# A change to a kernel

A Trainium2 kernel in Tile. Each change is traced through the code before it is run; then its result is given, and at the end why.

## The kernel

This version passes the check below.

~~~python
from contextlib import ExitStack
from functools import partial
import concourse.bass as bass
import concourse.tile as tile
from concourse import mybir
from concourse.masks import make_identity
from concourse._compat import with_exitstack
F32 = mybir.dt.float32
BF16 = mybir.dt.bfloat16
FP8 = mybir.dt.float8e4
I32 = mybir.dt.int32
U32 = mybir.dt.uint32
AF = mybir.ActivationFunctionType
ALU = mybir.AluOpType
AX = mybir.AxisListType
PSUM = bass.MemoryType.PSUM
DRAM = bass.MemoryType.DRAM
P = 128
MAGIC = 12582912.0
LN_EPS = 1e-5
Q_EPS = 1e-8
R127 = 1.0 / 127.0
R448 = 1.0 / 448.0
F8_MAX = 240.0
UNIT = 1.0 / (F8_MAX / 2) ** 2
class InOrder:
    def __init__(self, tc, engine):
        self.tc, self.engine = tc, engine
    def __getattr__(self, name):
        method = getattr(self.engine, name)
        def issue(*args, **kwargs):
            return self.tc.keep_in_program_order(method(*args, **kwargs))
        return issue
@with_exitstack
def tile_flamingo_block(
    ctx: ExitStack,
    tc: tile.TileContext,
    x: bass.AP,
    cond: bass.AP,
    mask: bass.AP,
    g_xattn: bass.AP,
    g_ffn: bass.AP,
    wq: bass.AP,
    bq: bass.AP,
    wk: bass.AP,
    bk: bass.AP,
    wv: bass.AP,
    bv: bass.AP,
    wo: bass.AP,
    bo: bass.AP,
    w_gate: bass.AP,
    w_up: bass.AP,
    w_down: bass.AP,
    up_idx: bass.AP,
    down_idx: bass.AP,
    out: bass.AP,
):
    nc = tc.nc
    B, S, C = x.shape
    L = cond.shape[1]
    I = w_gate.shape[0]
    H = 16
    D = C // H
    KC = C // P
    IC = I // P
    TPB = S // P
    LC = L // P
    NT = B * TPB
    HPC = P // D
    NP = H // 2
    PPC = HPC // 2
    ISD = float(1.0 / (D ** 0.5))
    ICH = [(s, min(512, I - s)) for s in range(0, I, 512)]
    xf = x.rearrange("b s c -> (b s) c")
    of = out.rearrange("b s c -> (b s) c")
    const = ctx.enter_context(tc.tile_pool(name="const", bufs=1))
    dram = ctx.enter_context(tc.tile_pool(name="dram", bufs=1, space=DRAM))
    def ctile(shape, name, dt=F32):
        return const.tile(shape, dt, tag=name, name=name)
    x_sb = ctile([P, NT, C], "x_sb")
    def load_x(b):
        nc.sync.dma_start(
            x_sb[:, b * TPB : (b + 1) * TPB, :], x[b].rearrange("(t p) c -> p t c", p=P)
        )
    gate = ctile([P, 2], "gate")
    nc.scalar.dma_start(gate[:, 0:1], g_xattn.partition_broadcast(P))
    nc.scalar.dma_start(gate[:, 1:2], g_ffn.partition_broadcast(P))
    d_i = ctile([P, IC], "d_i", I32)
    nc.scalar.dma_start(d_i, down_idx.rearrange("(k p) -> p k", p=P))
    u_i = ctile([P, KC], "u_i", I32)
    nc.scalar.dma_start(u_i, up_idx.rearrange("(k p) -> p k", p=P))
    bq_c = ctile([P, KC], "bq_c")
    nc.scalar.dma_start(bq_c, bq.rearrange("(k p) -> p k", p=P))
    bk_c = ctile([P, KC], "bk_c")
    nc.scalar.dma_start(bk_c, bk.rearrange("(k p) -> p k", p=P))
    bv_b = ctile([P, C], "bv_b")
    nc.scalar.dma_start(bv_b, bv.partition_broadcast(P))
    bo_b = ctile([P, C], "bo_b")
    nc.scalar.dma_start(bo_b, bo.partition_broadcast(P))
    ident = ctile([P, P], "ident")
    make_identity(nc, ident)
    ident_b = ctile([P, P], "ident_b", BF16)
    nc.vector.tensor_copy(ident_b, ident)
    zeros = ctile([P, IC], "zeros", BF16)
    nc.vector.memset(zeros, 0.0)
    one_b = ctile([P, 1], "one_b", BF16)
    nc.vector.memset(one_b, 1.0)
    dd_i = ctile([P, IC], "dd_i", I32)
    for k in range(IC):
        nc.gpsimd.indirect_dma_start(
            out=dd_i[:, k : k + 1],
            out_offset=None,
            in_=down_idx.rearrange("(r e) -> r e", e=1),
            in_offset=bass.IndirectOffsetOnAxis(ap=d_i[:, k : k + 1].bitcast(U32), axis=0),
        )
    wT = {n: ctile([P, KC, I], f"{n}T", BF16) for n in ("gate", "up")}
    wdT = ctile([P, IC, C], "wdT", BF16)
    s_w = {n: ctile([P, IC], f"s_{n}") for n in ("gate", "up")}
    s_d = ctile([P, KC], "s_d")
    mu_b = ctile([P, C], "mu_b")
    md_b = ctile([P, I], "md_b", BF16)
    mx2 = ctile([P, NT], "mx2")
    var2 = ctile([P, NT], "var2")
    scr_w = {
        n: dram.tile([C, I], BF16, tag=f"scr_{n}", name=f"scr_{n}") for n in ("gate", "up")
    }
    scr_d = dram.tile([I, C], BF16, tag="scr_d", name="scr_d")
    held_d = [dram.tile([I, 1], BF16, tag=f"held{k}", name=f"held{k}") for k in range(IC)]
    scr_x = [dram.tile([C, S], BF16, tag=f"scr_x{b}", name=f"scr_x{b}") for b in range(B)]
    def fp8_grid(rp, src, rs, dst, n, name, v_bufs=3):
        v = rp.tile([P, n], F32, tag="r_v", name=f"v_{name}", bufs=v_bufs)
        nc.scalar.activation(v, src, AF.Identity, scale=rs)
        a = rp.tile([P, n], FP8, tag="r_a", name=f"a_{name}")
        nc.scalar.activation(a, v, AF.Abs, scale=0.5, saturate=False)
        q = rp.tile([P, n], FP8, tag="r_q", name=f"q_{name}")
        nc.vector.tensor_scalar(q, v, F8_MAX, -F8_MAX, ALU.min, ALU.max, saturate=False)
        nc.vector.scalar_tensor_tensor(dst, a, F8_MAX / 2, q, ALU.max, ALU.mult)
    def scale_of(pool, mx, s, name):
        nc.vector.tensor_scalar(s, mx, R448, None, ALU.mult)
        rs = pool.tile([P, s.shape[-1]], F32, tag="rs", name=f"rs_{name}")
        nc.vector.reciprocal(rs, s)
        return rs
    def int8_scale(pool, mx, s, name):
        nc.vector.tensor_scalar(s, mx, R127, Q_EPS, ALU.mult, ALU.max)
        rs = pool.tile([P, s.shape[-1]], F32, tag="rs8", name=f"rs8_{name}")
        nc.vector.reciprocal(rs, s)
        return rs
    def absmax(dst, src):
        nc.vector.tensor_reduce(dst, src, AX.X, ALU.max, apply_absolute_value=True)
    wp = ctx.enter_context(tc.tile_pool(name="wp", bufs=1))
    rp = ctx.enter_context(tc.tile_pool(name="rp", bufs=2))
    tl = ctx.enter_context(tc.tile_pool(name="tl", bufs=2))
    sm = ctx.enter_context(tc.tile_pool(name="sm", bufs=4))
    ps_h = ctx.enter_context(tc.tile_pool(name="ps_h", bufs=2, space=PSUM))
    ps_m = ctx.enter_context(tc.tile_pool(name="ps_m", bufs=4, space=PSUM))
    scales = {}
    def two_banks(name):
        return ps_h.tile([P, 2, 512], F32, tag="h", name=name)
    def bank(name, dt=F32):
        n = 512 if dt == F32 else 1024
        return ps_m.tile([P, n], dt, tag="m", name=name)
    with ExitStack() as actx:
        ld = actx.enter_context(tc.tile_pool(name="ld", bufs=2))
        kv = actx.enter_context(tc.tile_pool(name="kv", bufs=2))
        at = actx.enter_context(tc.tile_pool(name="at", bufs=2))
        one = actx.enter_context(tc.tile_pool(name="one", bufs=1))
        mv1 = wp.tile([P, NT, 2], F32, tag="mv1", name="mv1")
        rstd1, nmean1, sx, rsx, qa, qb = (
            wp.tile([P, NT], F32, tag=n, name=n)
            for n in ("rstd1", "nmean1", "sx", "rsx", "qa", "qb")
        )
        def norm_stats(t):
            st = sm.tile([P, 6], F32, tag="st", name=f"st1_{t}")
            nc.vector.bn_stats(st, x_sb[:, t, :])
            nc.vector.bn_aggr(mv1[:, t, :], st)
        def norm_rstd(t0, t1):
            ts = slice(t0, t1)
            nc.vector.tensor_scalar(rstd1[:, ts], mv1[:, ts, 1], LN_EPS, None, ALU.add)
            nc.scalar.activation(rstd1[:, ts], rstd1[:, ts], AF.Sqrt)
            nc.vector.reciprocal(rstd1[:, ts], rstd1[:, ts])
            nc.vector.tensor_scalar(nmean1[:, ts], mv1[:, ts, 0], -1.0, None, ALU.mult)
        def norm_max(t):
            xc = rp.tile([P, C], F32, tag="r_v", name=f"xc_{t}", bufs=3)
            nc.scalar.activation(xc, x_sb[:, t, :], AF.Identity, bias=nmean1[:, t : t + 1])
            absmax(sx[:, t : t + 1], xc)
        def norm_scales(t0, t1):
            ts = slice(t0, t1)
            nc.vector.tensor_tensor(sx[:, ts], sx[:, ts], rstd1[:, ts], ALU.mult)
            nc.vector.tensor_scalar(sx[:, ts], sx[:, ts], R127, Q_EPS, ALU.mult, ALU.max)
            nc.vector.reciprocal(rsx[:, ts], sx[:, ts])
            nc.vector.tensor_tensor(qa[:, ts], rsx[:, ts], rstd1[:, ts], ALU.mult)
            nc.vector.tensor_tensor(qb[:, ts], qa[:, ts], nmean1[:, ts], ALU.mult)
        def norm_steps(t0, t1):
            steps = [partial(norm_stats, t) for t in range(t0, t1)]
            steps += [partial(norm_rstd, t0, t1)]
            steps += [partial(norm_max, t) for t in range(t0, t1)]
            return steps + [partial(norm_scales, t0, t1)]
        wT8 = {}
        s8 = {}
        for n, w in (("q", wq), ("o", wo)):
            wT8[n] = wp.tile([P, KC, C], BF16, tag=f"w{n}T", name=f"w{n}T")
            s8[n] = wp.tile([P, KC], F32, tag=f"s_{n}", name=f"s_{n}")
        wTf = {n: wp.tile([P, KC, C], F32, tag=f"w{n}T", name=f"w{n}T") for n in ("k", "v")}
        def load_halves(n, w, tag):
            halves = []
            for i in range(2):
                wr = tl.tile([P, 2, C], F32, tag=tag, name=f"wr_{n}{i}")
                nc.sync.dma_start(
                    wr, w[i * 2 * P : (i + 1) * 2 * P, :].rearrange("(k p) c -> p k c", p=P)
                )
                halves.append(wr)
            return [halves[k // 2][:, k % 2, :] for k in range(KC)]
        def prep_fp32(n, rows):
            for k in range(KC):
                wr = rows[k]
                pt = bank(f"pt_{n}{k}")
                for cc in range(KC):
                    nc.tensor.transpose(
                        pt[:, cc * P : (cc + 1) * P], wr[:, cc * P : (cc + 1) * P], ident
                    )
                nc.scalar.copy(
                    wTf[n][:, :, k * P : (k + 1) * P], pt.rearrange("p (c o) -> p c o", o=P)
                )
        def round_int8(src, rs, dst, name):
            w = rp.tile([P, C], F32, tag="r_v", name=f"ri_{name}", bufs=3)
            nc.vector.tensor_scalar(w, src, rs, MAGIC, ALU.mult, ALU.add)
            nc.vector.tensor_scalar(dst, w, -MAGIC, None, ALU.add)
        def transpose_bf16(src, dst, n, name):
            pt = bank(f"tb_{name}", BF16)
            for k in range(n):
                nc.tensor.transpose(
                    pt[:, k * P : (k + 1) * P], src[:, k * P : (k + 1) * P], ident_b
                )
            nc.any.tensor_copy(dst, pt[:, : n * P].rearrange("p (k o) -> p k o", o=P))
        def load_rows(n, w, tag, bufs):
            tiles = []
            for k in range(KC):
                wr = at.tile([P, C], F32, tag=tag, name=f"wr_{n}{k}", bufs=bufs)
                nc.sync.dma_start(wr, w[k * P : (k + 1) * P, :])
                tiles.append(wr)
            return tiles
        def prep_int8(n, tiles):
            for k, wr in enumerate(tiles):
                sk = s8[n][:, k : k + 1]
                absmax(sk, wr)
                rs = int8_scale(sm, sk, sk, f"w{n}{k}")
                qw = tl.tile([P, C], BF16, tag="q8", name=f"qw_{n}{k}", bufs=4)
                round_int8(wr, rs, qw, f"w{n}{k}")
                transpose_bf16(qw, wT8[n][:, :, k * P : (k + 1) * P], KC, f"w{n}{k}")
        def row_bcast(dst, cols, name):
            n = cols.shape[-1]
            for k0 in range(0, n, 4):
                m = min(4, n - k0)
                pb = bank(f"rb_{name}{k0}")
                for k in range(m):
                    nc.tensor.matmul(
                        pb[:, k * P : (k + 1) * P],
                        cols[:, k0 + k : k0 + k + 1].to_broadcast([P, P]),
                        ident,
                        start=True,
                        stop=True,
                    )
                nc.vector.tensor_copy(dst[:, k0 * P : (k0 + m) * P], pb[:, : m * P])
        def held_up():
            iota = tl.tile([P, C], F32, tag="xm", name="iota", bufs=1)
            nc.gpsimd.iota(
                iota, [[1, C]], base=0, channel_multiplier=0, allow_small_or_imprecise_dtypes=True
            )
            u_f = sm.tile([P, KC], F32, tag="u_f", name="u_f", bufs=1)
            nc.vector.tensor_copy(u_f, u_i)
            pc = bank("count_u")
            for k in range(KC):
                oh = tl.tile([P, C], BF16, tag="q8", name=f"oh_{k}", bufs=4)
                nc.vector.tensor_scalar(oh, iota, u_f[:, k : k + 1], None, ALU.is_equal)
                nc.tensor.matmul(
                    pc, one_b.to_broadcast([P, P]), oh, start=(k == 0), stop=(k == KC - 1)
                )
            nc.vector.tensor_scalar(mu_b, pc, 1.0, None, ALU.min)
        def mark_down(k):
            nc.gpsimd.indirect_dma_start(
                out=held_d[k][:, :],
                out_offset=bass.IndirectOffsetOnAxis(ap=d_i[:, k : k + 1].bitcast(U32), axis=0),
                in_=one_b,
                in_offset=None,
            )
        def held_down():
            rows = one.tile([P, I], BF16, tag="wd", name="held_rows")
            for k in range(IC):
                nc.sync.dma_start(rows[k : k + 1, :], held_d[k].rearrange("c e -> e c"))
            for s0, n in ICH:
                pc = bank(f"count_d{s0}")
                nc.tensor.matmul(
                    pc[:, :n],
                    one_b[:IC].to_broadcast([IC, P]),
                    rows[:IC, s0 : s0 + n],
                    start=True,
                    stop=True,
                )
                nc.vector.tensor_scalar(md_b[:, s0 : s0 + n], pc[:, :n], 1.0, None, ALU.min)
        def behind(steps):
            left = []
            def both(f):
                rest = f()
                while left:
                    left.pop()()
                if rest:
                    left.append(rest)
            return [partial(both, f) for f in steps] + [partial(both, lambda: None)]
        def prep_up(n, w, k):
            wr = ld.tile([P, C], F32, tag="wr", name=f"wr_{n}{k}", bufs=2)
            nc.gpsimd.indirect_dma_start(
                out=wr,
                out_offset=None,
                in_=w,
                in_offset=bass.IndirectOffsetOnAxis(ap=dd_i[:, k : k + 1].bitcast(U32), axis=0),
            )
            nc.gpsimd.tensor_tensor(wr, wr, mu_b, ALU.mult)
            mx = sm.tile([P, 1], F32, tag="mx", name=f"mx_{n}{k}")
            absmax(mx, wr)
            rs = scale_of(sm, mx, s_w[n][:, k : k + 1], f"{n}{k}")
            qw = tl.tile([P, C], BF16, tag="q8", name=f"q_{n}{k}", bufs=4)
            fp8_grid(rp, wr, rs, qw, C, f"{n}{k}")
            return partial(
                transpose_bf16, qw, wT[n][:, :, k * P : (k + 1) * P], KC, f"{n}{k}"
            )
        def gather_up(n):
            nc.sync.dma_start(scr_w[n].rearrange("(k p) i -> p k i", p=P), wT[n])
            for k in range(KC):
                nc.gpsimd.indirect_dma_start(
                    out=wT[n][:, k, :],
                    out_offset=None,
                    in_=scr_w[n][:, :],
                    in_offset=bass.IndirectOffsetOnAxis(ap=u_i[:, k : k + 1].bitcast(U32), axis=0),
                )
        def prep_down(k):
            wr = one.tile([P, I], F32, tag="wd", name=f"wd_{k}")
            nc.sync.dma_start(wr, w_down[k * P : (k + 1) * P, :])
            nc.vector.tensor_tensor(wr, wr, md_b, ALU.mult)
            mx = sm.tile([P, 1], F32, tag="mx", name=f"mx_d{k}")
            absmax(mx, wr)
            rs = scale_of(sm, mx, s_d[:, k : k + 1], f"d{k}")
            qws = []
            for s0, n in ICH:
                qws.append(tl.tile([P, 512], BF16, tag="q8", name=f"q_d{k}_{s0}", bufs=4))
                fp8_grid(rp, wr[:, s0 : s0 + n], rs, qws[-1][:, :n], n, f"d{k}_{s0}")
            def turned():
                for (s0, n), qw in zip(ICH, qws):
                    transpose_bf16(
                        qw,
                        wdT[:, s0 // P : (s0 + n) // P, k * P : (k + 1) * P],
                        n // P,
                        f"d{k}_{s0}",
                    )
            return turned
        def gather_down():
            nc.sync.dma_start(scr_d.rearrange("(k p) o -> p k o", p=P), wdT)
            for k in range(IC):
                nc.gpsimd.indirect_dma_start(
                    out=wdT[:, k, :],
                    out_offset=None,
                    in_=scr_d[:, :],
                    in_offset=bass.IndirectOffsetOnAxis(ap=d_i[:, k : k + 1].bitcast(U32), axis=0),
                )
        def load_batch(b):
            cr = ld.tile([P, LC, C], F32, tag="cr", name=f"cr_{b}", bufs=1)
            nc.sync.dma_start(cr, cond[b].rearrange("(t p) c -> p t c", p=P))
            mk = ld.tile([P, TPB, L], F32, tag="mk", name=f"mk_{b}")
            nc.sync.dma_start(mk, mask[b].rearrange("(t p) l -> p t l", p=P))
            return cr, mk
        def project_kv(b, cr):
            cT = ld.tile([P, KC, L], F32, tag="cT", name=f"cT_{b}", bufs=1)
            kT = kv.tile([P, KC, L], F32, tag="kT", name=f"kT_{b}")
            v = []
            def transposed(lt):
                pt = bank(f"ct_{b}_{lt}")
                for cc in range(KC):
                    nc.tensor.transpose(
                        pt[:, cc * P : (cc + 1) * P], cr[:, lt, cc * P : (cc + 1) * P], ident
                    )
                nc.scalar.copy(
                    cT[:, :, lt * P : (lt + 1) * P], pt.rearrange("p (c o) -> p c o", o=P)
                )
            def keys(oc):
                pk = bank(f"pk_{b}_{oc}")
                for cc in range(KC):
                    nc.tensor.matmul(
                        pk[:, :L],
                        wTf["k"][:, cc, oc * P : (oc + 1) * P],
                        cT[:, cc, :],
                        start=(cc == 0),
                        stop=(cc == KC - 1),
                    )
                nc.scalar.activation(
                    kT[:, oc, :], pk[:, :L], AF.Identity, bias=bk_c[:, oc : oc + 1]
                )
            def values(lt):
                if lt == 0:
                    v.append(kv.tile([P, LC, C], F32, tag="v", name=f"v_{b}"))
                pv = bank(f"pv_{b}_{lt}")
                for cc in range(KC):
                    nc.tensor.matmul(
                        pv,
                        cT[:, cc, lt * P : (lt + 1) * P],
                        wTf["v"][:, cc, :],
                        start=(cc == 0),
                        stop=(cc == KC - 1),
                    )
                nc.vector.tensor_tensor(v[0][:, lt, :], pv, bv_b, ALU.add)
            steps = [partial(transposed, lt) for lt in range(LC)]
            steps += [partial(keys, oc) for oc in range(KC)]
            steps += [partial(values, lt) for lt in range(LC)]
            return kT, v, steps
        def project_q(b):
            qT = kv.tile([P, KC, S], F32, tag="qT", name=f"qT_{b}")
            qxT = tl.tile([P, KC, S], BF16, tag="qxT", name=f"qxT_{b}")
            sxb = one.tile([P, S], F32, tag="sxb", name=f"sxb_{b}")
            qx = {}
            def rows():
                for nt in range(TPB):
                    t = b * TPB + nt
                    xc = rp.tile([P, C], F32, tag="r_v", name=f"xq_{t}", bufs=3)
                    nc.scalar.activation(
                        xc,
                        x_sb[:, t, :],
                        AF.Identity,
                        bias=qb[:, t : t + 1],
                        scale=qa[:, t : t + 1],
                    )
                    qx[nt] = tl.tile([P, C], BF16, tag="q8", name=f"qx_{t}", bufs=4)
                    nc.vector.tensor_scalar(qx[nt], xc, MAGIC, -MAGIC, ALU.add, ALU.add)
            def turned():
                pt = bank(f"qt_{b}", BF16)
                for nt in range(TPB):
                    for cc in range(KC):
                        nc.tensor.transpose(
                            pt[:, cc * S + nt * P : cc * S + (nt + 1) * P],
                            qx[nt][:, cc * P : (cc + 1) * P],
                            ident_b,
                        )
                nc.any.tensor_copy(qxT, pt.rearrange("p (c n) -> p c n", n=S))
                row_bcast(sxb, sx[:, b * TPB : (b + 1) * TPB], f"sx{b}")
            def queries(oc):
                pq = bank(f"pq_{b}_{oc}")
                for cc in range(KC):
                    nc.tensor.matmul(
                        pq[:, :S],
                        wT8["q"][:, cc, oc * P : (oc + 1) * P],
                        qxT[:, cc, :],
                        start=(cc == 0),
                        stop=(cc == KC - 1),
                    )
                nc.vector.scalar_tensor_tensor(
                    qT[:, oc, :], pq[:, :S], s8["q"][:, oc : oc + 1], sxb, ALU.mult, ALU.mult
                )
                nc.gpsimd.tensor_scalar(
                    qT[:, oc, :], qT[:, oc, :], bq_c[:, oc : oc + 1], ISD, ALU.add, ALU.mult
                )
            return qT, [rows, turned] + [partial(queries, oc) for oc in range(KC)]
        def attention(b, qT, kT, v, mk):
            o = tl.tile([P, TPB, C], F32, tag="o", name=f"o_{b}")
            sums = sm.tile([P, TPB, H], F32, tag="sums", name=f"sums_{b}", bufs=2)
            rsum = sm.tile([P, TPB, H], F32, tag="rsum", name=f"rsum_{b}", bufs=2)
            probs, probsT, poT = {}, {}, {}
            def in_turn(products):
                products[0]()
                with tc.high_priority():
                    for product in products[1:]:
                        tc.keep_in_program_order(product())
            def scores(i):
                if i % PPC:
                    return
                oc = i // PPC
                heads = range(oc * HPC, (oc + 1) * HPC)
                halves = [two_banks(f"s_{b}_{oc}_{j}") for j in range(PPC)]
                pss = {
                    h: halves[j // 2][:, j % 2, :].rearrange("p (n l) -> p n l", l=L)
                    for j, h in enumerate(heads)
                }
                def product(nt, h):
                    r0 = (h % HPC) * D
                    return nc.tensor.matmul(
                        pss[h][:, nt, :],
                        qT[r0 : r0 + D, oc, nt * P : (nt + 1) * P],
                        kT[r0 : r0 + D, oc, :],
                        start=True,
                        stop=True,
                    )
                in_turn([partial(product, nt, h) for nt in range(TPB) for h in heads])
                for h in heads:
                    sn = at.tile([P, TPB, L], F32, tag="sn", name=f"sn_{b}_{h}")
                    pr = at.tile([P, TPB, L], F32, tag="pr", name=f"pr_{b}_{h}", bufs=6)
                    nm = sm.tile([P, TPB], F32, tag="nm", name=f"nm_{b}_{h}")
                    for nt in range(TPB):
                        nc.vector.tensor_tensor_reduce(
                            out=sn[:, nt, :],
                            in0=pss[h][:, nt, :],
                            in1=mk[:, nt, :],
                            scale=-1.0,
                            scalar=3.0e38,
                            op0=ALU.add,
                            op1=ALU.min,
                            accum_out=nm[:, nt : nt + 1],
                        )
                        nc.scalar.activation(
                            pr[:, nt, :],
                            sn[:, nt, :],
                            AF.Exp,
                            bias=nm[:, nt : nt + 1],
                            scale=-1.0,
                            accum_out=sums[:, nt, h : h + 1],
                        )
                    probs[h] = pr
            def transposed(i):
                for h in (2 * i, 2 * i + 1):
                    pr = probs.pop(h)
                    pst = bank(f"t_{b}_{h}").rearrange("p (c n) -> p c n", n=S)
                    for nt in range(TPB):
                        for lc in range(LC):
                            nc.tensor.transpose(
                                pst[:, lc, nt * P : (nt + 1) * P],
                                pr[:, nt, lc * P : (lc + 1) * P],
                                ident,
                            )
                    pT = at.tile([P, LC, S], F32, tag="pT", name=f"pT_{b}_{h}", bufs=6)
                    if b == B - 1 and h % 2 == 0:
                        nc.vector.tensor_copy(pT, pst)
                    else:
                        nc.scalar.copy(pT, pst)
                    probsT[h] = pT
            def weighted(oc):
                heads = range((oc + 1) * HPC - 1, oc * HPC - 1, -1)
                poT[oc] = bank(f"poT_{b}_{oc}")[:, :S]
                def product(lc, h):
                    r0 = (h % HPC) * D
                    return nc.tensor.matmul(
                        poT[oc][r0 : r0 + D, :],
                        v[0][:, lc, h * D : (h + 1) * D],
                        probsT[h][:, lc, :],
                        start=(lc == 0),
                        stop=(lc == LC - 1),
                    )
                in_turn([partial(product, lc, h) for lc in range(LC) for h in heads])
                for h in heads:
                    del probsT[h]
                oT = tl.tile([P, S], F32, tag="oT", name=f"oT_{b}_{oc}", bufs=1)
                nc.scalar.copy(oT, poT[oc])
                poT[oc] = oT
            def normalised(oc):
                oT = poT.pop(oc)
                po = bank(f"po_{b}_{oc}")
                for nt in range(TPB):
                    nc.tensor.transpose(
                        po[:, nt * P : (nt + 1) * P], oT[:, nt * P : (nt + 1) * P], ident
                    )
                hs = slice(oc * HPC, (oc + 1) * HPC)
                nc.vector.reciprocal(rsum[:, :, hs], sums[:, :, hs])
                for nt in range(TPB):
                    nc.vector.tensor_tensor(
                        o[:, nt, oc * P : (oc + 1) * P].rearrange("p (h d) -> p h d", d=D),
                        po[:, nt * P : (nt + 1) * P].rearrange("p (h d) -> p h d", d=D),
                        rsum[:, nt, hs].unsqueeze(2).to_broadcast([P, HPC, D]),
                        ALU.mult,
                    )
            def products(i):
                if i % PPC == PPC - 1:
                    weighted(i // PPC)
            def finished(i):
                if i % PPC == PPC - 1:
                    normalised(i // PPC)
            return o, (scores, transposed, products, finished)
        def project_out(b, o):
            so = sm.tile([P, TPB], F32, tag="so", name=f"so_{b}")
            qoT = tl.tile([P, KC, S], BF16, tag="qxT", name=f"qoT_{b}")
            qo = {}
            def rows():
                mx = sm.tile([P, TPB], F32, tag="mxo", name=f"mxo_{b}")
                absmax(mx, o)
                rs = int8_scale(sm, mx, so, f"o{b}")
                for nt in range(TPB):
                    qo[nt] = tl.tile([P, C], BF16, tag="q8", name=f"qo_{b}_{nt}", bufs=4)
                    round_int8(o[:, nt, :], rs[:, nt : nt + 1], qo[nt], f"o{b}_{nt}")
            def turned():
                pt = bank(f"ot_{b}", BF16)
                for nt in range(TPB):
                    for cc in range(KC):
                        nc.tensor.transpose(
                            pt[:, cc * S + nt * P : cc * S + (nt + 1) * P],
                            qo[nt][:, cc * P : (cc + 1) * P],
                            ident_b,
                        )
                nc.any.tensor_copy(qoT, pt.rearrange("p (c n) -> p c n", n=S))
            def product(nt):
                t = b * TPB + nt
                py = bank(f"py_{t}")
                for cc in range(KC):
                    nc.tensor.matmul(
                        py,
                        qoT[:, cc, nt * P : (nt + 1) * P],
                        wT8["o"][:, cc, :],
                        start=(cc == 0),
                        stop=(cc == KC - 1),
                    )
                y = rp.tile([P, C], F32, tag="r_v", name=f"y_{t}", bufs=3)
                nc.vector.scalar_tensor_tensor(
                    y, py, so[:, nt : nt + 1], so_b, ALU.mult, ALU.mult
                )
                nc.gpsimd.tensor_tensor(x_sb[:, t, :], x_sb[:, t, :], bo_b, ALU.add)
                nc.gpsimd.tensor_tensor(x_sb[:, t, :], x_sb[:, t, :], y, ALU.add)
            return [rows, turned] + [partial(product, nt) for nt in range(TPB)]
        def quantise_x2(b):
            xT = tl.tile([P, KC, S], BF16, tag="x2T", name=f"x2T_{b}", bufs=1)
            def rows(nt):
                t = b * TPB + nt
                st = sm.tile([P, 6], F32, tag="st", name=f"st2_{t}")
                nc.vector.bn_stats(st, x_sb[:, t, :])
                mv = sm.tile([P, 2], F32, tag="mv", name=f"mv2_{t}")
                nc.vector.bn_aggr(mv, st)
                nc.vector.tensor_copy(var2[:, t : t + 1], mv[:, 1:2])
                xm = tl.tile([P, C], F32, tag="xm", name=f"xm_{t}", bufs=1)
                nc.vector.scalar_tensor_tensor(
                    xm, x_sb[:, t, :], mv[:, 0:1], mu_b, ALU.subtract, ALU.mult
                )
                mx = sm.tile([P, 1], F32, tag="mx", name=f"mx2_{t}")
                absmax(mx, xm)
                rs = scale_of(sm, mx, mx2[:, t : t + 1], f"x2_{t}")
                q2 = tl.tile([P, C], BF16, tag="q8", name=f"q2_{t}", bufs=4)
                fp8_grid(rp, xm, rs, q2, C, f"x2_{t}")
                return partial(
                    transpose_bf16, q2, xT[:, :, nt * P : (nt + 1) * P], KC, f"x2_{t}"
                )
            def store():
                nc.sync.dma_start(scr_x[b].rearrange("(k p) n -> p k n", p=P), xT)
            return behind([partial(rows, nt) for nt in range(TPB)]) + [store]
        cr, mk = load_batch(0)
        rows_k = load_halves("k", wk, "o")
        load_x(0)
        rows_v = load_rows("v", wv, "pT", 6)
        rows_q = load_rows("q", wq, "pr", 6)
        two = one.tile([P, 2, C], F32, tag="wd", name="wr_o01")
        nc.sync.dma_start(two, wo[: 2 * P, :].rearrange("(k p) c -> p k c", p=P))
        rows_o = [two[:, 0, :], two[:, 1, :]]
        for k in (2, 3):
            wr = ld.tile([P, C], F32, tag="wr", name=f"wr_o{k}", bufs=2)
            nc.sync.dma_start(wr, wo[k * P : (k + 1) * P, :])
            rows_o.append(wr)
        for b in range(1, B):
            load_x(b)
        tg = wp.tile([P, 2], F32, tag="tg", name="tg")
        nc.scalar.activation(tg, gate, AF.Tanh)
        nc.vector.tensor_copy(gate, tg)
        held_up()
        prep_fp32("k", rows_k)
        for f in norm_steps(0, TPB):
            f()
        kT, v, steps = project_kv(0, cr)
        for f in steps[: LC + KC]:
            f()
        prep_int8("q", rows_q)
        qT, q_steps = project_q(0)
        for f in q_steps:
            f()
        prep_fp32("v", rows_v)
        for f in steps[LC + KC :]:
            f()
        prep_int8("o", rows_o)
        def out_scales():
            row_bcast(so_b, s8["o"], "so")
            nc.vector.tensor_scalar(so_b, so_b, gate[:, 0:1], None, ALU.mult)
            nc.vector.tensor_scalar(bo_b, bo_b, gate[:, 0:1], None, ALU.mult)
        so_b = wp.tile([P, C], F32, tag="so_b", name="so_b")
        for table in held_d:
            nc.sync.dma_start(table.rearrange("(p k) e -> p (k e)", p=P), zeros)
        def gate_piece(k):
            mark_down(k)
            return prep_up("gate", w_gate, k)
        pieces = behind([partial(gate_piece, k) for k in range(IC)])
        pieces += behind(
            [partial(gather_up, "gate")] + [partial(prep_up, "up", w_up, k) for k in range(IC)]
        )
        pieces += behind(
            [partial(gather_up, "up"), held_down] + [partial(prep_down, k) for k in range(KC)]
        )
        pieces += [gather_down]
        def spread(slots, steps, first, end):
            for k, f in enumerate(steps):
                slots[first + k * (end - first) // len(steps)].append(f)
        s_x = wp.tile([P, NT], F32, tag="s_x", name="s_x")
        def row_scales(t0, t1):
            ts = slice(t0, t1)
            nc.vector.tensor_scalar(s_x[:, ts], var2[:, ts], LN_EPS, None, ALU.add)
            nc.scalar.activation(s_x[:, ts], s_x[:, ts], AF.Sqrt)
            nc.vector.reciprocal(s_x[:, ts], s_x[:, ts])
            nc.vector.scalar_tensor_tensor(
                s_x[:, ts], mx2[:, ts], UNIT, s_x[:, ts], ALU.mult, ALU.mult
            )
        def ffn_scales():
            for n, tag in (("gate", "wkT"), ("up", "wvT")):
                scales[n] = wp.tile([P, I], F32, tag=tag, name=f"sb_{n}")
                row_bcast(scales[n], s_w[n], n)
        def down_scales():
            scales["down"] = sd_b = wp.tile([P, C], F32, tag="wqT", name="sd_b")
            row_bcast(sd_b, s_d, "sd")
            nc.vector.tensor_scalar(sd_b, sd_b, gate[:, 1:2], None, ALU.mult)
        parts = {}
        for g in range(B * NP + 2):
            b, i = divmod(g, NP)
            if g == B * NP:
                slots[:2] = [], [partial(row_scales, 0, NT - TPB)]
            elif i == 0:
                slots = [[] for _ in range(NP)]
                o, parts[b] = attention(b, qT, kT, v, mk)
                if b == 0:
                    spread(slots, norm_steps(TPB, NT), 0, 4)
                    spread(slots, [out_scales], 5, 6)
                if b + 1 < B:
                    cr, mk = load_batch(b + 1)
                    kT, v, kv_steps = project_kv(b + 1, cr)
                    qT, q_steps = project_q(b + 1)
                    spread(slots, kv_steps, 0, 6)
                    spread(slots, q_steps, 4 if b == 0 else 3, 7)
                if b > 0:
                    spread(slots, project_out(b - 1, o_last) + quantise_x2(b - 1), 3, NP)
                if b < B - 1:
                    n0, n1 = (len(pieces) * k // (B - 1) for k in (b, b + 1))
                    spread(slots, pieces[n0:n1], 4 if b == 0 else 0, NP)
                if b == B - 1:
                    spread(slots, [ffn_scales, down_scales], 1, 5)
                o_last = o
            for lag in range(4):
                if 0 <= g - lag < B * NP:
                    parts[(g - lag) // NP][lag]((g - lag) % NP)
            for f in slots[i]:
                f()
        behind_heads = [partial(parts[B - 1][3], NP - 1)]
        behind_heads += project_out(B - 1, o_last) + quantise_x2(B - 1)
        behind_heads += [partial(row_scales, NT - TPB, NT)]
    with ExitStack() as fctx:
        fx = fctx.enter_context(tc.tile_pool(name="fx", bufs=3))
        fw = fctx.enter_context(tc.tile_pool(name="fw", bufs=2))
        fs = fctx.enter_context(tc.tile_pool(name="fs", bufs=4))
        pe, dve, act, pool = (
            InOrder(tc, e) for e in (nc.tensor, nc.vector, nc.scalar, nc.gpsimd)
        )
        HI = I // 2
        QI = HI // 2
        xg, tiles = {}, [{} for _ in range(NT)]
        def two(a):
            return a.rearrange("p (j q) -> p j q", q=QI)
        def gather_x(t):
            b, nt = divmod(t, TPB)
            if b >= B:
                return
            if nt == 0:
                xg[b] = fx.tile([P, KC, S], BF16, tag="xg", name=f"xg_{b}")
            for k in range(nt * KC // TPB, (nt + 1) * KC // TPB):
                pool.indirect_dma_start(
                    out=xg[b][:, k, :],
                    out_offset=None,
                    in_=scr_x[b][:, :],
                    in_offset=bass.IndirectOffsetOnAxis(ap=u_i[:, k : k + 1].bitcast(U32), axis=0),
                )
        def product(t, n, half):
            b, nt = divmod(t, TPB)
            ph = two_banks(f"p_{n}_{t}_{half}")
            for j in range(2):
                c0 = half * HI + j * QI
                for k in range(KC):
                    pe.matmul(
                        ph[:, j, :QI],
                        xg[b][:, k, nt * P : (nt + 1) * P],
                        wT[n][:, k, c0 : c0 + QI],
                        start=(k == 0),
                        stop=(k == KC - 1),
                    )
            tiles[t][n, half] = ph
        def scaled(t, n, half):
            h = tiles[t]
            u = fw.tile([P, HI], F32, tag=f"s_{n}", name=f"s_{n}_{t}_{half}")
            dve.scalar_tensor_tensor(
                two(u),
                h.pop((n, half))[:, :, :QI],
                s_x[:, t : t + 1],
                two(scales[n][:, half * HI : (half + 1) * HI]),
                ALU.mult,
                ALU.mult,
            )
            h["s", n, half] = u
        def silu(t, half):
            h = tiles[t]
            h["sl", half] = fw.tile([P, HI], F32, tag="sl", name=f"sl_{t}_{half}")
            act.activation(h["sl", half], h["s", "gate", half], AF.Silu)
        def gated(t, half):
            h = tiles[t]
            if half == 0:
                h["tt"] = fw.tile([P, I], F32, tag="tt", name=f"tt_{t}")
            pool.tensor_tensor(
                h["tt"][:, half * HI : (half + 1) * HI],
                h["s", "up", half],
                h["sl", half],
                ALU.mult,
            )
        def largest(t):
            h = tiles[t]
            mx = fs.tile([P, 1], F32, tag="mx", name=f"mxt_{t}")
            dve.tensor_reduce(mx, h["tt"], AX.X, ALU.max, apply_absolute_value=True)
            st = fs.tile([P, 1], F32, tag="st", name=f"st_{t}")
            dve.tensor_scalar(st, mx, R448, None, ALU.mult)
            h["rs"] = fs.tile([P, 1], F32, tag="rs", name=f"rs_t_{t}")
            dve.reciprocal(h["rs"], st)
            h["sy"] = fs.tile([P, 1], F32, tag="sy", name=f"sy_{t}")
            dve.tensor_scalar(h["sy"], st, UNIT, None, ALU.mult)
        def grid_parts(t):
            h = tiles[t]
            h["v"] = fw.tile([P, I], F32, tag="v", name=f"v_t_{t}")
            act.activation(h["v"], h["tt"], AF.Identity, scale=h["rs"])
            h["a"] = fw.tile([P, I], FP8, tag="a", name=f"a_t_{t}")
            act.activation(h["a"], h["v"], AF.Abs, scale=0.5, saturate=False)
        def grid_whole(t):
            h = tiles[t]
            q = fw.tile([P, I], FP8, tag="q", name=f"q_t_{t}")
            dve.tensor_scalar(q, h["v"], F8_MAX, -F8_MAX, ALU.min, ALU.max, saturate=False)
            h["qt"] = fw.tile([P, I], BF16, tag="qt", name=f"qt_{t}")
            dve.scalar_tensor_tensor(h["qt"], h["a"], F8_MAX / 2, q, ALU.max, ALU.mult)
        def turned(t):
            h = tiles[t]
            h["qT"] = fw.tile([P, IC, P], BF16, tag="qT", name=f"qtT_{t}")
            for k0 in range(0, IC, 8):
                m = min(8, IC - k0)
                pt = bank(f"ptq_{t}_{k0}", BF16).rearrange("p (k o) -> p k o", o=P)
                for k in range(m):
                    pe.transpose(pt[:, k, :], h["qt"][:, (k0 + k) * P : (k0 + k + 1) * P], ident_b)
                act.copy(h["qT"][:, k0 : k0 + m, :], pt[:, :m, :])
        def down(t):
            h = tiles[t]
            h["py"] = bank(f"yp_{t}")
            for k in range(IC):
                pe.matmul(
                    h["py"], h["qT"][:, k, :], wdT[:, k, :], start=(k == 0), stop=(k == IC - 1)
                )
        def finished(t):
            h = tiles[t]
            yo = fw.tile([P, C], F32, tag="yo", name=f"yo_{t}")
            dve.scalar_tensor_tensor(
                yo, h["py"], h["sy"], scales["down"], ALU.mult, ALU.mult
            )
            pool.tensor_tensor(yo, yo, x_sb[:, t, :], ALU.add)
            nc.sync.dma_start(of[t * P : (t + 1) * P, :], yo)
            tiles[t] = None
        for t in range(TPB + 1):
            gather_x(t)
        product(0, "gate", 0)
        product(0, "up", 0)
        for t in range(NT + 2):
            a, b, c = t < NT, 0 <= t - 1 < NT, 0 <= t - 2 < NT
            d = a and t + 1 < NT
            steps = [
                (a, scaled, t, "gate", 0),
                (a, product, t, "gate", 1),
                (a, silu, t, 0),
                (a, scaled, t, "up", 0),
                (a, product, t, "up", 1),
                (a, gated, t, 0),
                (a, gather_x, t + TPB + 1),
                (b, largest, t - 1),
                (b, grid_parts, t - 1),
                (c, down, t - 2),
                (a, scaled, t, "gate", 1),
                (d, product, t + 1, "gate", 0),
                (a, silu, t, 1),
                (a, scaled, t, "up", 1),
                (d, product, t + 1, "up", 0),
                (a, gated, t, 1),
                (b, grid_whole, t - 1),
                (b, turned, t - 1),
                (c, finished, t - 2),
            ]
            for due, f, *args in steps:
                if due:
                    f(*args)
            if t < len(behind_heads):
                behind_heads[t]()
_INS = [
    "x",
    "ctx_2048",
    "mask_BxSxS2_ff0",
    "g_xattn",
    "g_ffn",
    "L0_xattn_wq",
    "L0_xattn_bq",
    "L0_xattn_wk",
    "L0_xattn_bk",
    "L0_xattn_wv",
    "L0_xattn_bv",
    "L0_xattn_wo",
    "L0_xattn_bo",
    "L0_ffn_w_gate",
    "L0_ffn_w_up",
    "L0_ffn_w_down",
    "L0_ffn_up_reorder_index",
    "L0_ffn_down_reorder_index",
]
_OUTS = [((8, 256, 512), "float32")]
def kernel(**inputs):
    import numpy as _np
    import concourse.bacc as _bacc
    import concourse.tile as _tile
    from concourse import mybir as _mybir
    from concourse.bass_utils import run_bass_kernel_spmd as _run
    nc = _bacc.Bacc("TRN2", target_bir_lowering=False, num_devices=1)
    arrays, args = {}, []
    for name in _INS:
        a = _np.ascontiguousarray(inputs[name])
        arrays[f"in_{name}_dram"] = a
        args.append(
            nc.dram_tensor(
                f"in_{name}_dram", a.shape, _mybir.dt.from_np(a.dtype), kind="ExternalInput"
            ).ap()
        )
    for i, (shape, dtype) in enumerate(_OUTS):
        dt = _mybir.dt.from_np(_np.dtype(dtype))
        args.append(nc.dram_tensor(f"out_{i}_dram", shape, dt, kind="ExternalOutput").ap())
    with _tile.TileContext(nc) as tc:
        tile_flamingo_block(tc, *args)
    r = _run(nc, [arrays], core_ids=[0])
    got = tuple(r.results[0][f"out_{i}_dram"] for i in range(len(_OUTS)))
    return got[0]
~~~

## The check

Each version is built for the chip and then run in the instruction-level simulator with its race detector on. The run must end, and the outputs must be finite and agree with the reference within bounds. A version can fail by a data race, a semaphore race, a deadlock, NaN or inf, wrong values, a read of memory that it has not written, or a refusal by the build. The simulator fills memory that was never written with NaN and refuses most reads of bytes that still belong to an earlier tile. Tile gives a tile its slot at its first write; tiles of one tag take their slots in the order in which the code first writes them, while other ready work may be reordered; a deadlock over slots is found when the kernel is built. The race detector takes semaphore waits and drains, with what follows from them, as order. Queue order serves between TensorE's matmuls and transposes, except in the row-tile case below; on another engine it does not order a compute instruction's write after an earlier compute instruction's read, whatever the distance. It also counts as data races, when nothing orders them, two engines on one PSUM bank and 32-partition quadrant, reads included; two matmuls from different row tiles of one tiling mode into one bank and quadrant; and two Pool instructions in which different Q7 cores both read or both write the same 16 partitions, the cores being counted from each operand's start partition. A wait on an engine's compute instruction covers its earlier compute instructions. Most reads of SBUF or PSUM bytes last written under another tensor's name are refused, padding included.

## Change 1, to the kernel above

~~~diff
--- before.py
+++ after.py
@@ -471,45 +471,44 @@
                     return
                 oc = i // PPC
                 heads = range(oc * HPC, (oc + 1) * HPC)
-                halves = [two_banks(f"s_{b}_{oc}_{j}") for j in range(PPC)]
-                pss = {
-                    h: halves[j // 2][:, j % 2, :].rearrange("p (n l) -> p n l", l=L)
-                    for j, h in enumerate(heads)
-                }
+                four = [
+                    two_banks(f"s_{b}_{oc}_{nt}").rearrange("p a (b l) -> p (a b) l", l=L)
+                    for nt in range(TPB)
+                ]
                 def product(nt, h):
                     r0 = (h % HPC) * D
                     return nc.tensor.matmul(
-                        pss[h][:, nt, :],
+                        four[nt][:, h % HPC, :],
                         qT[r0 : r0 + D, oc, nt * P : (nt + 1) * P],
                         kT[r0 : r0 + D, oc, :],
                         start=True,
                         stop=True,
                     )
-                in_turn([partial(product, nt, h) for nt in range(TPB) for h in heads])
                 for h in heads:
-                    sn = at.tile([P, TPB, L], F32, tag="sn", name=f"sn_{b}_{h}")
-                    pr = at.tile([P, TPB, L], F32, tag="pr", name=f"pr_{b}_{h}", bufs=6)
-                    nm = sm.tile([P, TPB], F32, tag="nm", name=f"nm_{b}_{h}")
-                    for nt in range(TPB):
+                    probs[h] = at.tile([P, TPB, L], F32, tag="pr", name=f"pr_{b}_{h}", bufs=8)
+                for nt in range(TPB):
+                    in_turn([partial(product, nt, h) for h in heads])
+                    nm = sm.tile([P, HPC], F32, tag="nm", name=f"nm_{b}_{oc}_{nt}")
+                    for j, h in enumerate(heads):
+                        pr = probs[h][:, nt, :]
                         nc.vector.tensor_tensor_reduce(
-                            out=sn[:, nt, :],
-                            in0=pss[h][:, nt, :],
+                            out=pr,
+                            in0=four[nt][:, j, :],
                             in1=mk[:, nt, :],
                             scale=-1.0,
                             scalar=3.0e38,
                             op0=ALU.add,
                             op1=ALU.min,
-                            accum_out=nm[:, nt : nt + 1],
+                            accum_out=nm[:, j : j + 1],
                         )
                         nc.scalar.activation(
-                            pr[:, nt, :],
-                            sn[:, nt, :],
+                            pr,
+                            pr,
                             AF.Exp,
-                            bias=nm[:, nt : nt + 1],
+                            bias=nm[:, j : j + 1],
                             scale=-1.0,
                             accum_out=sums[:, nt, h : h + 1],
                         )
-                    probs[h] = pr
             def transposed(i):
                 for h in (2 * i, 2 * i + 1):
                     pr = probs.pop(h)
@@ -635,7 +634,7 @@
         rows_k = load_halves("k", wk, "o")
         load_x(0)
         rows_v = load_rows("v", wv, "pT", 6)
-        rows_q = load_rows("q", wq, "pr", 6)
+        rows_q = load_rows("q", wq, "pr", 8)
         two = one.tile([P, 2, C], F32, tag="wd", name="wr_o01")
         nc.sync.dma_start(two, wo[: 2 * P, :].rearrange("(k p) c -> p k c", p=P))
         rows_o = [two[:, 0, :], two[:, 1, :]]
~~~

### Trace

1. The diff, hunk by hunk.
- Hunk 1a: the PSUM score tiles change from `halves[j]` (tag "h", one per head pair) to `four[nt]` (tag "h", one per row block `nt`), viewed as `p (a b) l` with `l=L`. The matmul output becomes `four[nt][:, h % HPC, :]`.
- Hunk 1b: `probs[h]` is allocated for all heads first, with tag "pr" and `bufs=8`. `in_turn` is called once per `nt`. Tag "sn" is gone. `nm` becomes `[P, HPC]` per `nt`. The reduce writes into `pr`, and Exp runs in place.
- Hunk 2: `load_rows("q", wq, "pr", 8)` gives tag "pr" the same `bufs` as hunk 1b.

2. Shapes. The output is (8, 256, 512), so B=8, S=256, C=512, H=16, D=32, KC=4, TPB=2, HPC=128/32=4, PPC=2 and NP=8. L is not printed, and the input name `ctx_2048` could suggest a larger value. The code resolves it:
- `pst = bank(...).rearrange("p (c n) -> p c n", n=S)` gives 512/256 = 2 chunks, indexed by `lc` in `range(LC)`, and `pT` of shape `[P, LC, S]` is copied from the whole of `pst`. So LC=2 and L=256.
- The old `pss[h]` split 512 columns into `n` blocks of L, indexed by `nt` in 0..1, which agrees with L=256.

3. The new view. `two_banks` is `[P, 2, 512]` fp32: two banks of 2 KiB per partition. The pattern `p a (b l) -> p (a b) l` with l=256 gives b=2. The step of `a` is 512 and the step of `b` is 256, so the merged dimension has 4 entries with a uniform step of 256 and forms a plain access pattern. Placement within one tile:
- j=0: bank A, columns 0..255 (bytes 0..1023)
- j=1: bank A, columns 256..511 (bytes 1024..2047)
- j=2: bank B, columns 0..255
- j=3: bank B, columns 256..511

Each output is 256 fp32 columns inside one bank, which is a legal size for one matmul.

4. Row tiles of the products. `r0 = (h % HPC) * D`, and the operands are `qT[r0 : r0 + D, ...]` and `kT[r0 : r0 + D, oc, :]`. K is 32 and the start partitions are 0, 32, 64 and 96 for j = 0..3. The Trainium skill, page "TensorE: Matmul & The Clock Gate", states that the row of the tile position follows the start partition of the operands in SBUF, and that such K=32 matmuls in distinct row groups run concurrently. The four heads are therefore four row tiles of one tiling mode. The stationary operand has 128 columns (`nt * P : (nt + 1) * P`), so each output covers partitions 0..127, all four quadrants.

5. Bank ownership before the change. `halves[j // 2][:, j % 2, :]` gave head j a whole bank: j=0 in halves[0] bank A, j=1 in halves[0] bank B, j=2 in halves[1] bank A, j=3 in halves[1] bank B. The two writes into each bank (nt=0 and nt=1) had the same `r0`, hence the same row tile, and TensorE queue order served between them. The diff removes that pairing of one bank to one row tile.

6. Do two row tiles now write one bank and quadrant without a wait? First trip: g=0, b=0, i=0, oc=0, heads 0..3, nt=0. `in_turn([partial(product, nt, h) for h in heads])` issues:
- h=0: rows 0..31, to `four[0]` bank A, columns 0..255
- h=1: rows 32..63, to `four[0]` bank A, columns 256..511
- h=2: rows 64..95, to `four[0]` bank B, columns 0..255
- h=3: rows 96..127, to `four[0]` bank B, columns 256..511

Heads 0 and 1 share bank A on all quadrants from different row tiles. Heads 2 and 3 share bank B in the same way.

7. What orders h=0 and h=1? `in_turn` runs `products[0]()` and then `tc.keep_in_program_order(product())` under `tc.high_priority()`. The bodies of these two helpers are not printed. The printed lines ask for issue order and priority on the TensorE queue and name no semaphore and no drain. The two matmuls have no data dependence: they read different partitions and write disjoint columns. The first reader, the `tensor_tensor_reduce` on `four[0][:, 0, :]`, comes after all four in the code, so no VectorE wait lies between them. Tile gives these two TensorE instructions queue order only, and the check does not accept queue order between different row tiles of one tiling mode that write one bank and quadrant. The Trainium skill, page "PSUM — Partial Sum Buffer", states that different row tiles cannot use one bank at the same time, that software has to synchronise them, and that two such writes into one bank and quadrant raise the collision error. Disjoint columns in the bank do not help. The check lists exactly this pair as a data race.

8. Middle and last trips. At b=3, i=4: oc=2, heads 8..11, `h % HPC` = 0..3, with the same placement. At b=7, i=6: oc=3, heads 12..15, again the same. The pair recurs 2 banks × 2 row blocks × 4 chunks × 8 batches = 128 times, independent of schedule.

9. Could a slot deadlock stop the build first? Tag "h" has 2 slots and each `scores` call takes 2 tiles. `four[nt]` is released after its four reduces, and those need "pr" and "nm" slots.
- "pr": 8 slots. At g=0, heads 0..3 are written; the 4 `rows_q` tiles were already consumed by `prep_int8("q", rows_q)`. At g=1, `transposed(0)` frees heads 0 and 1. At g=2, `scores(2)` writes heads 4..7 while heads 2 and 3 are live, 6 in all, before `transposed(1)` frees 2 and 3. The peak is 6 of 8. First writes occur at nt=0 in the order j=0..3.
- "nm": pool `sm` has 4 slots and each call takes 2 tiles, each freed after its four Exp reads.

No cycle forms over these tags.

10. SBUF space. A "pr" tile is 2×256×4 = 2048 bytes per partition, the same as a `[P, C]` row tile. Two more slots add 4096 bytes. Removing "sn" (2 slots × 2048) frees 4096 bytes. "nm" goes from 8 to 16 bytes. The net growth is a few bytes at most, so no sum is needed.

11. In-place use of `pr`. The reduce writes `probs[h][:, nt, :]` on VectorE with one PSUM input and one SBUF input, which is legal. ScalarE then reads and writes the same pattern exactly, with no partial overlap. `nm[:, j : j + 1]` is written by `accum_out` before it is read as `bias`. These are tile dependences for which Tile emits semaphores. Both `nt` halves are written before `transposed` reads them at lag 1 or later, so no unwritten bytes are read.

12. Values and flags. Every product has `start=True, stop=True`. The start of h=1 clears the written-bits of bank A but keeps the data of h=0, and nothing accumulates there. `four[nt][:, j, :]` has j = h % 4, matching the write, and `sums[:, nt, h : h + 1]` keeps its index. The reads of each bank by VectorE follow the matmuls into that tensor's bank under Tile's same-bank serialisation of two engines. The arithmetic equals the old one.

13. Weighing. Space, slots, operands and indices close in steps 3 and 9 to 12, so the build is expected to go through. The one fault found is in steps 6 and 7: matmuls from row tiles 0 and 32 write bank A of `four[0]` with queue order only. It is present on every schedule and is met at the first `scores` call. The remaining uncertainty is a builder check that refuses this pair before simulation; the printed lines show none. The forecast is a failure by data race, a PSUM bank conflict between row tiles.

Verdict before the run: it fails with a data race (chance of passing: 4 in 100).

### Result

The version failed with a data race.

~~~text
PsumBankConflict: PSUM bank conflict (core 0): PE WRITE(s_0_0_0_565) and the earlier PE WRITE(s_0_0_0_565) both use PSUM bank 0, partitions 0-31, and nothing orders them: the earlier instruction is PE instruction #147 and engine PE is only synchronized with PE instructions through #130. PSUM collision: two Tensor Engine matmuls from different row tiles (stationary operands at SBUF partitions 0 and 32, tiling mode 32x128) write the same PSUM bank quadrant (partitions 0-127 and 0-127) without ordering. The PE array runs different row tiles of one tiling mode concurrently; on trn2 this is NRT error 1004 (PSUM_COLLISION) at 4 or more fp32 columns per matmul and silently wrong sums at 1-2 columns.
Prior Instruction I-571 :  PE Matmult wait:S[Pool_49]>=6 out=[dt.float32@s_0_0_0_565_set:[[1024, 128], [1, 256]]] in=[dt.float32@kT_0_301_set:[[1024, 32], [1, 256]], dt.float32@qT_0_394_set:[[1024, 32], [1, 128]]] start_tensor_calc=True stop_tensor_calc=True tile_size=(32, 128) tile_position=(0, 0) 
Current Instruction I-572 :  PE Matmult out=[dt.float32@s_0_0_0_565_set+256:[[1024, 128], [1, 256]]] in=[dt.float32@kT_0_301_set+32768:[[1024, 32], [1, 256]], dt.float32@qT_0_394_set+32768:[[1024, 32], [1, 128]]] start_tensor_calc=True stop_tensor_calc=True tile_size=(32, 128) tile_position=(32, 0) 
~~~

## Trying a fix

Steps 6 and 7 found it: I-571 (head 0, SBUF partition 0) and I-572 (head 1, partition 32, offset +256) write bank 0 of `s_0_0_0_565` unordered. A repair can give each head its own bank again, with row blocks as that bank's halves.

~~~diff
--- before.py
+++ after.py
@@ -472,12 +472,13 @@
                 oc = i // PPC
                 heads = range(oc * HPC, (oc + 1) * HPC)
-                four = [
-                    two_banks(f"s_{b}_{oc}_{nt}").rearrange("p a (b l) -> p (a b) l", l=L)
-                    for nt in range(TPB)
+                halves = [
+                    two_banks(f"s_{b}_{oc}_{j}").rearrange("p a (n l) -> p a n l", l=L)
+                    for j in range(PPC)
                 ]
                 def product(nt, h):
-                    r0 = (h % HPC) * D
+                    j = h % HPC
+                    r0 = j * D
                     return nc.tensor.matmul(
-                        four[nt][:, h % HPC, :],
+                        halves[j // 2][:, j % 2, nt, :],
                         qT[r0 : r0 + D, oc, nt * P : (nt + 1) * P],
                         kT[r0 : r0 + D, oc, :],
@@ -494,5 +495,5 @@
                         nc.vector.tensor_tensor_reduce(
                             out=pr,
-                            in0=four[nt][:, j, :],
+                            in0=halves[j // 2][:, j % 2, nt, :],
                             in1=mk[:, nt, :],
                             scale=-1.0,
~~~

Each bank now receives matmuls from one row tile only, so queue order serves within it. The new risk is that a second-block product writes a bank whose first half VectorE has just read; Tile serialises two engines on one bank, so a semaphore should order it. Tags, slots and SBUF space are as in the failing version, and the in-place Exp stays. A hidden second fault there is the main doubt, and a small one. Chance of passing: 89 in 100.

The patched version passed the check.

The run confirms that one head per bank closes the race; the patched version was not run on a chip. It cures the fault. It gives up the tile per row block: both `halves` stay in use until the second block is read, and a head's second product waits for VectorE's read of its first. The in-place Exp, `bufs=8` and `nm` passed together.

## Why change 1 failed

The rule that decides the case stands in the Trainium skill, page "PSUM — Partial Sum Buffer": different row tiles may not write one bank and quadrant at once, disjoint columns included. Queue order does not separate them, and `in_turn` fixes issue order only. Before the change, `halves[j // 2][:, j % 2, :]` protected these lines: both writes into a head's bank came from one row tile. A chip would be harmed: 256 fp32 columns per matmul are above the threshold of 4, so error 1004 is due (not run on a chip).

The trace in hindsight. Steps 6 and 7 decided it. Step 7 rested on the unprinted bodies of `keep_in_program_order` and `high_priority`; I-572 shows no wait, and the detector found nothing that orders the pair, which settles that doubt. `L` = 256 was inferred in step 2, and the output pattern `[1, 256]` confirms it. The doubt of step 13 is settled: the build accepted the kernel, which also bears out steps 9 and 10. The count of 128 pairs in step 8 recounts as 2 × 2 × 4 × 8; only the first was reported. The patched version keeps the products inside the `nt` loop, and its pass shows that VectorE's reads between two products of one bank are ordered.

To carry over. When a change regroups the PSUM outputs of matmuls that run in different row tiles, as here K=32 matmuls whose operands start at partitions 0, 32, 64 and 96, list for each bank and quadrant which row tiles write it. Where two different row tiles of one tiling mode write one bank and quadrant, give them separate banks or a wait between them, even on disjoint columns.
